# Router logits split into high and low accumulation phases, with the second unit's mixing moved later in the prologue

A Trainium2 kernel in raw Bass, reviewed for correctness before it was run.

## The reference

~~~python
import numpy as np
import jax
import jax.numpy as jnp
def _softmax(x, axis=-1):
    return jax.nn.softmax(x, axis=axis)
def _gelu(x):
    return jax.nn.gelu(x, approximate=True)
def _silu(x):
    return jax.nn.silu(x)
def _sigmoid(x):
    return jax.nn.sigmoid(x)
def _layernorm(x, axis=-1, eps=1e-05):
    m = jnp.mean(x, axis=axis, keepdims=True)
    v = jnp.var(x, axis=axis, keepdims=True)
    return (x - m) / jnp.sqrt(v + eps)
def _scatter_add(tgt, idx, src, axis=0):
    return tgt.at[idx].add(src)
def _segment_sum(src, seg, n):
    return jax.ops.segment_sum(src, seg, n)
kernel_name = 'mk_xattn_ffn_d1_seqx_r8_09ea27'
def setup_inputs(seed: int=0):
    np.random.seed(seed)
    _w = jnp.asarray
    def _rec_inputs():
        import jax
        import jax.numpy as jnp
        _rk = jax.random.key(seed)
        x = 0.0001212 + 1 * jax.random.normal(jax.random.fold_in(_rk, 1), (16, 64, 256), jnp.float32)
        _lenS = 64 - jax.random.randint(jax.random.fold_in(_rk, 7), (16,), 0, max(1, 64 // 4) + 1, jnp.int32)
        _lenS2 = 64 - jax.random.randint(jax.random.fold_in(_rk, 8), (16,), 0, max(1, 64 // 4) + 1, jnp.int32)
        _ctx_2048P = jax.random.normal(jax.random.fold_in(_rk, 11), (16, 16, 256), jnp.float32)
        _ctx_2048c = jax.random.dirichlet(jax.random.fold_in(_rk, 511), 0.3 * jnp.ones((16,), jnp.float32), (16, 64))
        _ctx_2048t = jnp.einsum('bsk,bkd->bsd', _ctx_2048c, _ctx_2048P)
        _ctx_2048t = _ctx_2048t * jax.lax.rsqrt(jnp.mean(jnp.square(_ctx_2048t)) + 1e-12) * 0.953939
        ctx_2048 = 0.000173663 + 1.0001 * (_ctx_2048t + 0.3 * jax.random.normal(jax.random.fold_in(_rk, 611), (16, 64, 256), jnp.float32))
        return (x, ctx_2048)
    x, ctx_2048 = _rec_inputs()
    def _L0_xattn_setup():
        import jax, jax.numpy as jnp
        import numpy as np
        B_DIM, T_DIM, C_DIM = (16, 128, 256)
        def _wkv(w, u, k, v):
            Bn, Tn, Cn = k.shape
            NEG_INF = jnp.float32(-1e+38)
            def step(carry, kv_t):
                p, q, o = carry
                kt, vt = kv_t
                no = jnp.maximum(o, u + kt)
                A = jnp.exp(o - no)
                E = jnp.exp(u + kt - no)
                y = (A * p + E * vt) / (A * q + E)
                no2 = jnp.maximum(w + o, kt)
                A2 = jnp.exp(w + o - no2)
                E2 = jnp.exp(kt - no2)
                return ((A2 * p + E2 * vt, A2 * q + E2, no2), y)
            init = (jnp.zeros((Bn, Cn), k.dtype), jnp.zeros((Bn, Cn), k.dtype), jnp.full((Bn, Cn), NEG_INF, k.dtype))
            kT = jnp.moveaxis(k, 1, 0)
            vT = jnp.moveaxis(v, 1, 0)
            _, yT = jax.lax.scan(step, init, (kT, vT))
            return jnp.moveaxis(yT, 0, 1)
        key = jax.random.key(seed)
        k1, k2, k3, k4 = jax.random.split(key, 4)
        w = -jnp.exp(jax.random.normal(k1, (C_DIM,), jnp.float32))
        u = jax.random.normal(k2, (C_DIM,), jnp.float32)
        k = jax.random.normal(k3, (B_DIM, T_DIM, C_DIM), jnp.float32)
        v = jax.random.normal(k4, (B_DIM, T_DIM, C_DIM), jnp.float32)
        return {'B': B_DIM, 'T': T_DIM, 'C': C_DIM, 'w': w, 'u': u, 'k': k, 'v': v}
    _L0_xattn_all = _L0_xattn_setup()
    _L0_xattn_in = {k: v for k, v in _L0_xattn_all.items() if k in ('w', 'u')}
    del _L0_xattn_all
    def _L0_ffn_setup():
        import jax, jax.numpy as jnp
        import numpy as np
        HIDDEN = 256
        INTER = 96
        N_EXPERTS = 32
        TOP_K = 8
        key = jax.random.key(seed)
        k = jax.random.split(key, 5)
        s = 1.0 / np.sqrt(HIDDEN)
        return {'hidden_states': jax.random.normal(k[0], (1, 128, HIDDEN), jnp.float32), 'gate_w': jax.random.normal(k[1], (HIDDEN, N_EXPERTS), jnp.float32) * s, 'w_gate': jax.random.normal(k[2], (N_EXPERTS, HIDDEN, INTER), jnp.float32) * s, 'w_up': jax.random.normal(k[3], (N_EXPERTS, HIDDEN, INTER), jnp.float32) * s, 'w_down': jax.random.normal(k[4], (N_EXPERTS, INTER, HIDDEN), jnp.float32) * (1.0 / np.sqrt(INTER))}
    _L0_ffn_all = _L0_ffn_setup()
    _L0_ffn_in = {k: v for k, v in _L0_ffn_all.items() if k in ('gate_w', 'w_gate', 'w_up', 'w_down')}
    del _L0_ffn_all
    return {'x': x, 'ctx_2048': ctx_2048, 'L0_xattn_w': _L0_xattn_in['w'], 'L0_xattn_u': _L0_xattn_in['u'], 'L0_ffn_gate_w': _L0_ffn_in['gate_w'], 'L0_ffn_w_gate': _L0_ffn_in['w_gate'], 'L0_ffn_w_up': _L0_ffn_in['w_up'], 'L0_ffn_w_down': _L0_ffn_in['w_down']}
def reference(x, ctx_2048, L0_xattn_w, L0_xattn_u, L0_ffn_gate_w, L0_ffn_w_gate, L0_ffn_w_up, L0_ffn_w_down):
    import jax
    import jax.numpy as jnp
    def _L0_xattn_ref(B, T, C, w, u, k, v):
        import jax, jax.numpy as jnp
        import numpy as np
        B_DIM, T_DIM, C_DIM = (16, 128, 256)
        def _wkv(w, u, k, v):
            Bn, Tn, Cn = k.shape
            NEG_INF = jnp.float32(-1e+38)
            def step(carry, kv_t):
                p, q, o = carry
                kt, vt = kv_t
                no = jnp.maximum(o, u + kt)
                A = jnp.exp(o - no)
                E = jnp.exp(u + kt - no)
                y = (A * p + E * vt) / (A * q + E)
                no2 = jnp.maximum(w + o, kt)
                A2 = jnp.exp(w + o - no2)
                E2 = jnp.exp(kt - no2)
                return ((A2 * p + E2 * vt, A2 * q + E2, no2), y)
            init = (jnp.zeros((Bn, Cn), k.dtype), jnp.zeros((Bn, Cn), k.dtype), jnp.full((Bn, Cn), NEG_INF, k.dtype))
            kT = jnp.moveaxis(k, 1, 0)
            vT = jnp.moveaxis(v, 1, 0)
            _, yT = jax.lax.scan(step, init, (kT, vT))
            return jnp.moveaxis(yT, 0, 1)
        return _wkv(w, u, k, v)
    def _L0_ffn_ref(hidden_states, gate_w, w_gate, w_up, w_down):
        import jax, jax.numpy as jnp
        import numpy as np
        HIDDEN = 256
        INTER = 96
        N_EXPERTS = 32
        TOP_K = 8
        B, S, H = hidden_states.shape
        E = gate_w.shape[1]
        x = hidden_states.reshape(-1, H)
        T = x.shape[0]
        K = TOP_K
        P = T * K
        C = 2 * (P // E)
        probs = jax.nn.softmax(x @ gate_w, axis=-1)
        w, sel = jax.lax.top_k(probs, K)
        w = w / jnp.sum(w, axis=-1, keepdims=True)
        flat_e = sel.reshape(-1)
        flat_t = jnp.repeat(jnp.arange(T), K)
        flat_w = w.reshape(-1)
        order = jnp.argsort(flat_e)
        se = flat_e[order]
        start = jnp.searchsorted(se, jnp.arange(E))
        pos = jnp.arange(P) - start[se]
        slot = jnp.where(pos < C, se * C + pos, E * C)
        slot_pair = jnp.full((E * C,), P, dtype=jnp.int32).at[slot].set(order.astype(jnp.int32), mode='drop')
        t_slot = jnp.concatenate([flat_t, jnp.array([T])])[slot_pair]
        w_slot = jnp.concatenate([flat_w, jnp.zeros((1,), flat_w.dtype)])[slot_pair]
        x_pad = jnp.concatenate([x, jnp.zeros((1, H), x.dtype)], axis=0)
        xg = x_pad[t_slot].reshape(E, C, H)
        g = jnp.einsum('ech,ehi->eci', xg, w_gate)
        u = jnp.einsum('ech,ehi->eci', xg, w_up)
        y = jnp.einsum('eci,eih->ech', jax.nn.silu(g) * u, w_down).reshape(E * C, H)
        out = jnp.zeros((T + 1, H), x.dtype).at[t_slot].add(w_slot[:, None] * y)
        return out[:T].reshape(B, S, H)
    x = x + _L0_xattn_ref(16, 64, 256, L0_xattn_w, L0_xattn_u, _layernorm(x, axis=-1), ctx_2048)
    x = x + _L0_ffn_ref(_layernorm(x, axis=-1), L0_ffn_gate_w, L0_ffn_w_gate, L0_ffn_w_up, L0_ffn_w_down)
    return x
_drawn_inputs = setup_inputs
def setup_inputs(seed=0):
    import zlib
    import numpy as np
    out = dict(_drawn_inputs(seed))
    spreads = {}
    factors = {}
    for name, (base, spread) in spreads.items():
        noise = np.random.default_rng([zlib.crc32(name.encode()), seed]).standard_normal(out[name].shape)
        drawn = base * np.exp(spread * noise) if base else spread * noise
        out[name] = jnp.asarray(drawn.astype(out[name].dtype))
    for name, factor in factors.items():
        out[name] = (out[name] * factor).astype(out[name].dtype)
    return out
~~~

## The kernel before

This version passed the check below.

Parts that the change does not touch are left out, as marked.

~~~python
from contextlib import ExitStack
import concourse.bass as bass
from concourse import mybir
F32 = mybir.dt.float32
F32R = mybir.dt.float32r
BF16 = mybir.dt.bfloat16
ALU = mybir.AluOpType
ACT = mybir.ActivationFunctionType
AX = mybir.AxisListType
P = 128
TOP = 8
EPS = 1e-5
LIMIT = 60.0
class Chain:
    def __init__(self, engine, sem):
        self.engine, self.sem, self.count, self.turn = engine, sem, 0, None
    def add(self, instruction):
        self.count += 1
        instruction.then_inc(self.sem, 1)
        return self.count if self.turn is None else self.turn * self.per_turn + self.count
    def wait(self, value):
        self.engine.wait_ge(self.sem, value)
    def link(self, instruction):
        self.wait(self.add(instruction))
    def enter(self, turn, per_turn):
        self.turn, self.per_turn, self.entered = turn, per_turn, self.count
    def leave(self, turns):
# ... lines 28 to 30 left out
class Unit:
    def __init__(self, n, tile, tiles, slot, norms, capped, by_log=False):
        self.n, self.tile, self.tiles, self.slot = n, tile, tiles, slot
        self.first_norm, self.second_norm = norms or (None, None)
# ... lines 35 to 38 left out
def program(nc, x, ctx_in, decay, bonus, gate_w, w_gate, w_up, w_down, out):
    NB, S, C = x.shape
    E, _, INTER = w_gate.shape
    T = NB * S
    TILES = T // P
    HALF = T // 2
    HT = TILES // 2
    KT = C // P
    BPT = P // S
    NT = 2
    CAP = 2 * (T * TOP // E)
    FT = E * INTER // P
    EG = 4
    GT = EG * INTER // P
    GF = EG * INTER
    QI = P // EG
    GROUPS = E // EG
    assert GT * P == GF and GT * QI == INTER and CAP >= HALF and KT == 2 and GROUPS % 2 == 0
    PART = KT * GF
# ... lines 58 to 64 left out
    with ExitStack() as stack:
        def sb(name, shape, dt=F32):
            return stack.enter_context(nc.sbuf_tensor(name, shape, dt))
        def sem(name):
            return stack.enter_context(nc.semaphore(name))
# ... lines 70 to 103 left out
        PAIRS = BPT * KT
# ... lines 105 to 127 left out
        bank = [stack.enter_context(nc.psum_tensor(f"bank{i}", [P, 512], F32)) for i in range(8)]
# ... lines 129 to 179 left out
        LATER = range(2, 2 + HT)
# ... lines 181 to 188 left out
        TURNS = GROUPS // 2
        TURN_STEPS = 2 * GT
        PASSES = (0, 1)
        WHOLE = (None,)
        FIRST_STEPS = GROUPS * GT + TURN_STEPS
        ALL_STEPS = FIRST_STEPS + GROUPS * GT
        FIRST_SPREADS = GROUPS + 2
        CYCLE = 5
# ... lines 197 to 266 left out
        def _(pool):
# ... lines 268 to 297 left out
            def keep_low(u):
                pool.wait_ge(h_lo_ready, u.n + 1)
                pool.tensor_copy(h_lo[:, :, bass.ds(u.tile * P, P)], tile_lo[:].bitcast(F32)).then_inc(h_lo_kept, 1)
            for u in first_units:
                power(u, u.first_norm)
            pool.wait_ge(gate_hi_ready, 1)
            pool.tensor_tensor(gate_lo[:], gate_sb[:], gate_hi[:].bitcast(F32), ALU.subtract).then_inc(gate_ready, 1)
            split_low(0, 0, 0)
            power(first, first.second_norm)
# ... lines 307 to 310 left out
            def product_low(n, k, p):
# ... lines 312 to 314 left out
                pool.tensor_tensor(t_lo[k % 2][:, c], t_sb[:, c], t_hi[k % 2][:, c].bitcast(F32), ALU.subtract).then_inc(t_lo_ready, 1)
            def turn(half, it, passes, beside={}, split=(1, 2), leave_last=False, tiles=None):
                for p in passes:
                    for k in range(TURN_STEPS):
# ... lines 319 to 349 left out
        def _(act):
# ... lines 351 to 377 left out
            def norm_apply(u, src, ready, norm):
                act.wait_ge(rstd_ready, norm + 1)
                row = u.norm_slot(norm)
                for t in range(u.tiles):
                    tile = u.tile + t
                    last = nc.scalar.activation(normed[row][:, t, :], src[:, bass.ds(tile, 1), :] if u.slot == 2 else src[:, tile, :],
                                                ACT.Identity, bias=offset[row][:, t:t + 1], scale=rstd[row][:, t:t + 1])
                last.then_inc(ready, 1)
# ... lines 386 to 397 left out
            def take_h(u):
                act.wait_ge(h_turned, u.n + 1)
                cols = u.tiles * P
                fr = h_ps[u.slot][:, 0:KT * cols].rearrange("p (k t) -> p k t", k=KT)
                if u.slot < 2:
                    at = u.tile * P
                    nc.scalar.activation(h_hi[:, :, at:at + cols], fr, ACT.Copy).then_inc(h_hi_ready, 1)
                else:
                    nc.scalar.activation(tile_hi[:], fr, ACT.Copy).then_inc(h_hi_ready, 1)
                    act.wait_ge(h_hi_ready, u.n + 1)
                    nc.scalar.activation(h_hi[:, :, bass.ds(u.tile * P, P)], tile_hi[:].bitcast(F32), ACT.Copy).then_inc(h_hi_kept, 1)
            def route_exps(u):
                act.wait_ge(max_ready, u.n + 1)
# ... lines 411 to 414 left out
            def take_route(u):
                act.wait_ge(parts_turned, u.n + 1)
                cols = u.tiles * P
                fr = parts_ps[u.slot][0:3 * E, 0:cols]
                nc.scalar.activation(route[:, bass.ds(u.tile * P, cols)], fr, ACT.Copy).then_inc(route_ready, 1)
            def widen(u):
                act.wait_ge(mask_ready, u.n + 1)
                for t in range(u.tiles):
                    last = nc.scalar.activation(wide[u.slot][1][:, t], chosen[:, u.tile + t, EG:2 * EG, None].to_broadcast([P, EG, QI]), ACT.Copy)
                last.then_inc(widened, 1)
            def fetch_silu(n):
# ... lines 426 to 432 left out
            nc.scalar.preload_act_table_set("natural_log_exp_and_others")
            norm_x(first)
            decay_factors(NT, factors[0])
            bonus_gain()
            exps(first)
            norm_x(second)
            exps(second)
            invert(first)
            act.wait_ge(gate_landed, 16)
            nc.scalar.activation(gate_hi[:], gate_sb[:], ACT.Copy).then_inc(gate_hi_ready, 1)
            for part in range(3):
                split_high(0, part, 0)
            decay_factors(1, factors[1])
            split_high(1, 0, 1)
            norm_h(first)
            invert(second)
            take_h(first)
            for part in range(1, 3):
                split_high(1, part, 1)
            route_exps(first_routed)
            def step(n, k, p, between=(), tiles=None):
                c = columns(p)
# ... lines 455 to 463 left out
                nc.scalar.activation(t_hi[k % 2][:, c], t_sb[:, c], ACT.Copy).then_inc(t_hi_ready, 1)
            def turn(half, it, passes, beside={}, split=(1, 2), tiles=None):
                for p in passes:
                    for k in range(TURN_STEPS):
                        step(steps_before(half, it) + (p or 0) * TURN_STEPS + k, k, p, beside.get((p or 0, k), []), tiles and (lambda: tiles(it, k)))
                        ahead = k // GT + 1
                        if ahead in split and p in (None, ahead - 1):
                            split_high(ahead % 2, k % GT, pair_before(half, it) * 2 + ahead, steps_of_last_user(half, it, ahead))
            third = later(2)
            turn(0, 0, PASSES, {(0, 2): [lambda: norm_h(second), lambda: widen(first_routed)],
                                (0, 3): [lambda: take_h(second), lambda: norm_x(third)],
                                (0, 4): [lambda: route_exps(second_routed), lambda: exps(third), lambda: fetch_silu(0)],
                                (1, 0): [lambda: widen(second_routed)],
                                (1, 1): [spread_experts],
                                (1, 2): [lambda: take_route(first_routed)],
                                (1, 4): [lambda: take_route(second_routed)]}, split=(2,))
            def tiles_beside(it, k):
                at, back, routed, front = cycle(it, k)
                if at == 0 and back.n > LATER[0]:
                    take_route(later_routed(back.n - 1))
                elif at == 1:
# ... lines 485 to 493 left out
            for it in range(1, TURNS):
                turn(0, it, WHOLE, tiles=tiles_beside, split=(1, 2) if it < TURNS - 1 else (1,))
            turn(1, 0, WHOLE, {(0, 2): [lambda: take_route(later_routed(LATER[-1]))]}, split=(2,))
            with act.Fori(1, TURNS - 1) as it:
                turn(1, it, WHOLE)
            turn(1, TURNS - 1, WHOLE, split=(1,))
        @block.tensor
        def _(pe):
            def turn_kv(u):
                if u is first:
                    pe.wait_ge(consts_ready, 1)
                pe.wait_ge(k_normed, u.n + 1)
                if u.slot < 2:
                    context = ctx_sb[:, u.tile:u.tile + u.tiles, :]
                else:
                    pe.wait_ge(tile_landed, (u.n - 1) * 16)
                    pe.wait_ge(h_normed, u.n)
                    context = ctx_tile[:]
                for to, src, turned in ((k_ps[u.slot], normed[u.slot][:], k_turned), (v_ps[u.slot], context, v_turned)):
                    if turned is v_turned and u.slot < 2:
                        pe.wait_ge(ctx_landed[u.slot], 16)
                    for t in range(u.tiles):
                        rows = src[:, t, :].rearrange("p (c k) -> p k c", k=KT)
                        for k in range(KT):
                            at = (k * u.tiles + t) * P
                            last = nc.tensor.transpose(to[:, at:at + P], rows[:, k, :], ident[:])
                    last.then_inc(turned, 1)
            def turn_mixed(u):
                pe.wait_ge(mixed_ready, u.n + 1)
                for t in range(u.tiles):
                    for k in range(KT):
                        at = (t * KT + k) * P
                        last = nc.tensor.transpose(mixed_ps[u.slot][:, at:at + P],
                                                   mixed[u.slot][:, (k * u.tiles + t) * P:(k * u.tiles + t + 1) * P], ident[:])
                last.then_inc(mixed_turned, 1)
            def turn_h(u):
                pe.wait_ge(h_normed, u.n + 1)
                if u.slot == 2:
                    pe.wait_ge(route_ready, u.n)
                    if isinstance(u.n, int) and u.n == 2:
                        pe.wait_ge(counted, 1)
                for t in range(u.tiles):
                    rows = normed[u.norm_slot(u.second_norm)][:, t, :].rearrange("p (c k) -> p k c", k=KT)
                    for k in range(KT):
                        at = (k * u.tiles + t) * P
                        last = nc.tensor.transpose(h_ps[u.slot][:, at:at + P], rows[:, k, :], ident[:])
                last.then_inc(h_turned, 1)
            def logits(u):
                if u.slot == 1:
                    pe.wait_ge(mask_ready, 1)
                if u is first_routed:
                    pe.wait_ge(gate_ready, 1)
                pe.wait_ge(h_hi_ready, u.n + 1)
                pe.wait_ge(h_lo_ready, u.n + 1)
                for t in range(u.tiles):
                    if u.slot < 2:
                        cols = slice((u.tile + t) * P, (u.tile + t + 1) * P)
                        hi, lo = h_hi[:, :, cols], h_lo[:, :, cols]
                    else:
                        hi, lo = tile_hi[:], tile_lo[:]
                    terms = [(a, b, k) for k in range(KT) for a, b in ((hi, gate_hi), (hi, gate_lo), (lo, gate_hi))]
                    for n, (a, b, k) in enumerate(terms):
                        last = nc.tensor.matmul(logits_ps[u.slot][:, t * E:(t + 1) * E], a[:, k, :], b[:, k, :],
                                                start=(n == 0), stop=(n == len(terms) - 1))
                last.then_inc(logits_ready, 1)
            def first_counts():
                pe.wait_ge(mask_ready, 2)
                pe.wait_ge(consts_ready, 2)
                chosen = [mask[slot][:, t, :] for slot in range(2) for t in range(NT)]
                for n, m in enumerate(chosen):
                    last = nc.tensor.matmul(first_counts_ps, ones_bf[:], m, start=(n == 0), stop=(n == len(chosen) - 1))
                last.then_inc(ranks_ready, 1)
            def ranks(u):
                pe.wait_ge(mask_ready, u.n + 1)
                nc.tensor.matmul(ranks_ps[:, 0:E], earlier[:], mask[u.slot][:, 0, :], start=True, stop=True)
                nc.tensor.matmul(ranks_ps[:, E:2 * E], ones_bf[:], mask[u.slot][:, 0, :], start=True, stop=True).then_inc(ranks_ready, 1)
            def turn_parts(u):
                pe.wait_ge(parts_ready, u.n + 1)
                if u.slot < 2:
                    pe.wait_ge(counted, 1)
                    pe.wait_ge(route_ready, u.n)
                to = parts_ps[u.slot]
                for t in range(u.tiles):
                    last = nc.tensor.transpose(to[0:3 * E, t * P:(t + 1) * P], parts[u.slot][:, t, :], ident_bf[:])
                last.then_inc(parts_turned, 1)
            def project(n, half, p, part, slot, j, group):
                c, tokens = columns(p), tokens_of(half, p)
                ps, ready = ((g_ps(j), g_ready), (u_ps(j), u_ready))[part]
                if part == 0 and (not isinstance(n, int) or n >= 2):
                    pe.wait_ge(t_ready, n)
                elif part == 1 and (not isinstance(n, int) or n >= 1):
                    pe.wait_ge(s_ready, n)
                if j == 0:
                    pe.wait_ge(w_hi_ready, group * 3 + (part + 1))
                    pe.wait_ge(w_lo_ready, group * 3 + (part + 1))
                terms = [(w, h, k) for k in range(KT) for w, h in ((whi, h_hi), (whi, h_lo), (wlo, h_hi))]
                for i, (w, h, k) in enumerate(terms):
                    last = nc.tensor.matmul(ps[:, c], up_weight(w, slot, part, k, j), h[:, k, tokens],
                                            start=(i == 0), stop=(i == len(terms) - 1))
                last.then_inc(ready, 1)
            def weights(n, half, p, slot, group, fresh=False):
                pe.wait_ge(t1_ready, n + 1)
                def turn_wide(t, w):
                    return nc.tensor.transpose(w_ps[:, t * P:(t + 1) * P], w.rearrange("p e i -> p (e i)"), ident[:])
                if p is not None:
                    pe.wait_ge(widened if slot else wide_ready, p + 1)
# ... lines 600 to 605 left out
                tiles = HT - fresh
                last = nc.tensor.matmul(w_ps[:, 0:tiles * P], spread[:].rearrange("p e i -> p (e i)")[:, group * P:(group + 1) * P],
                                        route[:, half * HALF:half * HALF + tiles * P], start=True, stop=True)
                if fresh:
                    pe.wait_ge(last_weighed, 1)
                    last = turn_wide(HT - 1, wide[0][0][:, 0])
                last.then_inc(w_turned, 1)
            def down(n, p, slot, j, odd, group, last=False):
                if j == 0:
                    pe.wait_ge(w_hi_ready, group * 3 + 3)
                    pe.wait_ge(w_lo_ready, group * 3 + 3)
                pe.wait_ge(t_hi_ready, n + 2)
                tiles = range(HT) if p is None else range(p * NT, (p + 1) * NT)
                def product(t, a, b, stop=False):
                    at = (t - tiles[0]) * P
                    return nc.tensor.matmul(y_tile(t), a[odd][:, at:at + P], down_weight(b, slot, j), start=False, stop=stop)
                for t in tiles:
                    product(t, t_hi, whi)
                    product(t, t_hi, wlo)
                pe.wait_ge(t_lo_ready, n + 2)
                for t in tiles:
                    done = product(t, t_lo, whi, last and t % NT == NT - 1)
                    if last and t == NT - 1:
                        done.then_inc(y_ready, 1)
                done.then_inc(down_done, 1)
            def keep_clock(count):
                for i in range(count):
                    nc.tensor.matmul(bank[6][:], zeros_bf[:, 0:P], zeros_bf[:], start=(i == 0), stop=(i == count - 1))
            def start_sum(m):
                nc.tensor.matmul(y_ps[m][:], zeros_bf[:, 0:P], zeros_bf[:], start=True, stop=False)
            def turn(half, it, passes, beside={}, after={}, tiles=None):
                first_turn = it == 0
                last_turn = half == 1 and it == TURNS - 1
                group = pair_before(half, it) * 2
                for p in passes:
                    for k in range(TURN_STEPS):
                        n = steps_before(half, it) + (p or 0) * TURN_STEPS + k
                        slot, j = k // GT, k % GT
                        started = half == 0 and first_turn and p == 0 and k == 0
                        if not started:
                            project(n, half, p, 1, slot, j, group + slot)
                        if tiles:
                            tiles[0](it, k)
                        if j == 0:
                            weights(n, half, p, slot, first_group(half, it) + slot, fresh=half == 1 and first_turn and k == 0)
                        if started:
                            pass
                        elif k < TURN_STEPS - 1:
                            project(n + 1, half, p, 0, (k + 1) // GT, (k + 1) % GT, group + (k + 1) // GT)
                        elif p == 0:
                            project(n + 1, half, 1, 0, 0, 0, group)
                        elif half == 0 and it == TURNS - 1:
                            pe.wait_ge(h_hi_kept, HT)
                            pe.wait_ge(h_lo_kept, HT)
# ... lines 660 to 664 left out
                        if tiles:
                            tiles[1](it, k)
                        if half == 0 and first_turn and k == 0:
                            start_sum(p)
                        if half and first_turn and k == 1:
                            pe.wait_ge(out_ready, 2)
                            for m in range(HT // NT):
                                start_sum(m)
                        if k > 0:
                            down(n - 1, p, (k - 1) // GT, (k - 1) % GT, (k - 1) % 2, group + (k - 1) // GT)
                        elif p == 1:
                            down(n - 1, 0, 1, GT - 1, 1, None)
                        elif half or not first_turn:
                            down(n - 1, 1 if half == 0 and it == 1 else None, 1, GT - 1, 1, None, last=half == 1 and first_turn)
                        for stage in after.get((p or 0, k), []):
                            stage()
                        if tiles:
                            tiles[2](it, k)
            pe.sem_inc(down_done, 2)
            pe.wait_ge(consts_ready, 1)
            keep_clock(10)
            for u in first_units:
                turn_kv(u)
            pe.wait_ge(inv_ready, 1)
            keep_clock(3)
            turn_mixed(first)
            keep_clock(14)
            turn_h(first)
            keep_clock(5)
            logits(first_routed)
            project(0, 0, 0, 0, 0, 0, 0)
            project(0, 0, 0, 1, 0, 0, 0)
            turn_mixed(second)
            project(1, 0, 0, 0, 0, 1, 0)
            third = later(2)
            turn(0, 0, PASSES, {(0, 3): [lambda: logits(second_routed), lambda: turn_kv(third)],
                                (1, 0): [first_counts],
                                (1, 1): [lambda: turn_parts(first_routed)],
                                (1, 3): [lambda: turn_parts(second_routed)],
                                (1, 5): [lambda: turn_mixed(third)]},
                 {(0, 2): [lambda: turn_h(second)]})
            def tiles_within(it, k):
                at, _, routed, _ = cycle(it, k)
                if at == 2:
                    logits(routed)
            def tiles_beside(it, k):
                at, back, routed, front = cycle(it, k)
                if at == 0 and back.n > LATER[0]:
                    turn_parts(later_routed(back.n - 1))
                elif at == 1:
                    turn_h(back)
                elif at == (3 if front else 2):
                    ranks(routed)
            def tiles_after(it, k):
                at, _, routed, front = cycle(it, k)
                if at == 1 and front:
                    turn_kv(front)
                elif at == 4:
                    turn_mixed(front)
            for it in range(1, TURNS):
                turn(0, it, WHOLE, tiles=(tiles_within, tiles_beside, tiles_after))
            turn(1, 0, WHOLE, {(0, 1): [lambda: turn_parts(later_routed(LATER[-1]))]})
            for it in range(1, TURNS - 1):
                turn(1, it, WHOLE)
            turn(1, TURNS - 1, WHOLE)
            down(ALL_STEPS - 1, None, 1, GT - 1, 1, None, last=True)
        @block.vector
        def _(dve):
# ... lines 733 to 745 left out
            def norm_stats(src, *units):
                rows = [u.norm_slot(u.first_norm if src is x_sb else u.second_norm) for u in units]
                for u, row in zip(units, rows):
                    for t in range(u.tiles):
                        last = nc.vector.bn_stats(stats[row][:, t, :], src[:, u.tile + t, :])
                link_settled(last)
                for u, row in zip(units, rows):
# ... lines 753 to 795 left out
            def fractions(u, q_done, p_done):
# ... lines 797 to 800 left out
                for now, before, done in (den, num) if s < 2 else (num, den):
                    chain.wait(done)
                    for k in range(KT):
                        rows = slice(k * per, (k + 1) * per)
                        last = nc.vector.scalar_tensor_tensor(out=now[:, rows, 1:], in0=now[:, rows, 1:], scalar=gain[:, k:k + 1],
                                                              in1=before[:, rows, 0:S - 1], op0=ALU.mult, op1=ALU.add)
                    if u.by_log and done is q_done:
                        last.then_inc(den_ready, 1)
                    else:
                        latest = chain.add(last)
                return latest
            def invert(u, done):
                chain.wait(done)
                link(nc.vector.reciprocal(inv[u.slot][:], den_ps[u.slot]))
            in_sums = {}
            def all_sums(u):
                in_sums[u.slot] = sums(u)
            def all_fractions(u):
                in_sums[u.slot] = fractions(u, *in_sums[u.slot])
            def end_sums(u):
                invert(u, in_sums[u.slot])
            def fractions_and_inverse(u):
                all_fractions(u)
                end_sums(u)
            def refine(u):
                s = u.slot
                dve.wait_ge(inv_ready, u.n + 1)
                link(nc.vector.tensor_tensor(den_ps[s], den_ps[s], inv[s][:], ALU.mult))
                link(nc.vector.scalar_tensor_tensor(out=inv[s][:], in0=den_ps[s], scalar=2.0, in1=inv[s][:],
                                                    op0=ALU.subtract, op1=ALU.mult))
            def mix(u):
                s = u.slot
                nc.vector.tensor_tensor(by_row(mixed[s])[:, :, 1:], num_ps[s][:, :, 1:], inv[s][:][:, :, 1:],
                                        ALU.mult).then_inc(mixed_ready, 1)
            def add_mixed(*units):
                for u in units:
                    dve.wait_ge(mixed_turned, u.n + 1)
                    for t in range(u.tiles):
                        y = mixed_ps[u.slot][:, t * C:(t + 1) * C].rearrange("p (k c) -> p c k", k=KT)
                        last = nc.vector.tensor_tensor(x1[:, u.tile + t, :].rearrange("p (c k) -> p c k", k=KT),
                                                       x_sb[:, u.tile + t, :].rearrange("p (c k) -> p c k", k=KT), y,
                                                       ALU.subtract if u.by_log else ALU.add)
                link_settled(last)
            def stats_h(u):
                norm_stats(x1, u)
            def h_low(u):
                dve.wait_ge(h_hi_ready, u.n + 1)
                cols = slice(u.tile * P, (u.tile + u.tiles) * P) if u.slot < 2 else None
                fr = h_ps[u.slot][:, 0:KT * u.tiles * P].rearrange("p (k t) -> p k t", k=KT)
                hi, lo = (h_hi[:, :, cols], h_lo[:, :, cols]) if u.slot < 2 else (tile_hi[:], tile_lo[:])
                nc.vector.tensor_tensor(lo, fr, hi.bitcast(F32), ALU.subtract).then_inc(h_lo_ready, 1)
            def largest(u):
                dve.wait_ge(logits_ready, u.n + 1)
                n = slice(0, u.tiles)
                nc.vector.tensor_reduce(neg_max[u.slot][:, n], wts[u.slot], AX.X, ALU.max, negate=True).then_inc(max_ready, 1)
            def choose(u):
                dve.wait_ge(expd_ready, u.n + 1)
                settle()
                n = slice(0, u.tiles)
                for t in range(u.tiles):
                    last = nc.vector.max(top[u.slot][:, t, :], wts[u.slot][:, t, :])
# ... lines 862 to 870 left out
                else:
# ... lines 872 to 876 left out
                    last.then_inc(wide_ready, 1)
            def normalise(u, to):
                for t in range(u.tiles):
                    last = nc.vector.scalar_tensor_tensor(out=to[:, t, :], in0=wts[u.slot][:, t, :],
                                                          scalar=top_sum[u.slot][:, 1, t:t + 1], in1=mask[u.slot][:, t, :],
                                                          op0=ALU.mult, op1=ALU.mult)
                last.then_inc(mask_ready, 1)
                dve.wait_ge(mask_ready, u.n + 1)
            def keep_chosen(u):
                normalise(u, chosen[:, u.tile:u.tile + u.tiles, :])
            def weigh_last(u):
                last_first = first_group(1, 0) * EG
# ... lines 889 to 893 left out
            def weigh(u):
                s, n = u.slot, slice(0, u.tiles)
                if u.slot < 2:
                    weights = chosen[:, u.tile:u.tile + u.tiles, :]
                else:
                    weights = wts[s][:, n, :]
                    if u.n < LATER[-1]:
                        dve.wait_ge(ranks_ready, u.n)
                        link(nc.vector.tensor_tensor(rank[:, 0, :], ranks_ps[:, 0:E], counts[:], ALU.add))
                    link(nc.vector.scalar_tensor_tensor(out=weights, in0=rank[:, n, :], scalar=float(CAP),
                                                        in1=weights, op0=ALU.is_lt, op1=ALU.mult))
                    link(nc.vector.tensor_tensor(counts[:], counts[:], ranks_ps[:, E:2 * E], ALU.add))
                part = [parts[s][:, n, i * E:(i + 1) * E] for i in range(3)]
                link(nc.vector.tensor_copy(part[0], weights))
                link(nc.vector.tensor_tensor(rest[s][:, n, :], weights, part[0], ALU.subtract))
                link(nc.vector.tensor_copy(part[1], rest[s][:, n, :]))
                nc.vector.tensor_tensor(part[2], rest[s][:, n, :], part[1], ALU.subtract).then_inc(parts_ready, 1)
            def count_first(_):
                dve.wait_ge(ranks_ready, 1)
                nc.vector.tensor_copy(counts[:], first_counts_ps).then_inc(counted, 1)
            for u in first_units:
                stats_x(u)
            bonus_parts()
            sums_done = sums(first)
            fractions(first, *sums_done)
            weighed = begin_sums(second)
            refine(first)
            mix(first)
            q_done = scan_keys(second)
            add_mixed(first)
            stats_h(first)
            p_done = scan_values(second, weighed)
            fractions(second, q_done, p_done)
            h_low(first)
            refine(second)
            largest(first_routed)
            mix(second)
            choose(first_routed)
            add_mixed(second)
            def step(n, k, p, spreads):
                c = columns(p)
                dve.wait_ge(w_turned, spreads)
                dve.wait_ge(s_ready, n + 1)
                dve.wait_ge(t_ready, n + 1)
                nc.vector.tensor_tensor(t1_sb[:, c], w_ps[:, c], s_sb[:, c], ALU.mult).then_inc(t1_ready, 1)
                dve.wait_ge(t1_ready, n + 2)
                dve.wait_ge(u_ready, n + 1)
                dve.wait_ge(t_hi_ready, n + 1)
                dve.wait_ge(t_lo_ready, n + 1)
                nc.vector.tensor_tensor(t_sb[:, c], u_ps(k)[:, c], t1_sb[:, c], ALU.mult).then_inc(t_ready, 1)
            def turn(half, it, passes, beside={}, tiles=None):
                for p in passes:
                    for k in range(TURN_STEPS):
                        step(steps_before(half, it) + (p or 0) * TURN_STEPS + k, k, p,
                             spreads_before(half, it) + (p or 0) * 2 + k // GT + 1)
                        for stage, u in beside.get((p or 0, k), []):
                            stage(u)
                        if tiles:
                            tiles(it, k)
            def add_output(half, q):
                for t in range(q * NT, (q + 1) * NT):
                    rows = x1[:, half * HT + t, :]
                    last = nc.vector.tensor_tensor(rows, rows, y_tile(t), ALU.add)
                last.then_inc(out_ready, 1)
            def first_output(q):
                if q:
                    dve.wait_ge(down_done, FIRST_STEPS + 2)
                else:
                    dve.wait_ge(y_ready, 1)
                add_output(0, q)
            third = later(2)
            turn(0, 0, PASSES, {(0, 0): [(stats_h, second), (keep_chosen, first_routed)],
                                (0, 1): [(stats_x, third)],
                                (0, 2): [(h_low, second)],
                                (0, 3): [(largest, second_routed)],
                                (0, 4): [(choose, second_routed), (keep_chosen, second_routed)],
                                (0, 5): [(weigh, first_routed)],
                                (1, 0): [(count_first, None), (all_sums, third)],
                                (1, 1): [(weigh, second_routed)],
                                (1, 2): [(all_fractions, third)],
                                (1, 3): [(end_sums, third)],
                                (1, 4): [(mix, third)]})
            def tiles_beside(it, k):
                at, back, routed, front = cycle(it, k)
                if at == 0:
                    add_mixed(back)
                    stats_h(back)
                    if front:
                        stats_x(front)
                elif at == 1:
                    h_low(back)
                elif at == 2:
                    largest(routed)
                    choose(routed)
                    if front:
                        all_sums(front)
# ... lines 990 to 996 left out
            for it in range(1, TURNS):
                turn(0, it, WHOLE, tiles=tiles_beside)
            turn(1, 0, WHOLE, {(0, 0): [(weigh, later_routed(LATER[-1])), (first_output, 0), (first_output, 1)]})
            with dve.Fori(1, TURNS - 1) as it:
                turn(1, it, WHOLE)
            turn(1, TURNS - 1, WHOLE)
            dve.wait_ge(t_hi_ready, ALL_STEPS + 1)
            dve.wait_ge(t_lo_ready, ALL_STEPS)
# ... lines 1005 to 1010 left out
_INS = ['x', 'ctx_2048', 'L0_xattn_w', 'L0_xattn_u', 'L0_ffn_gate_w', 'L0_ffn_w_gate', 'L0_ffn_w_up', 'L0_ffn_w_down']
_OUTS = [((16, 64, 256), 'float32')]
def kernel(**inputs):
# ... lines 1014 to 1016 left out
    from concourse.bass_utils import run_bass_kernel_spmd as _run
    nc = _bacc.Bacc("TRN2", target_bir_lowering=False, num_devices=1)
    arrays, args = {}, []
    for name in _INS:
        a = _np.ascontiguousarray(inputs[name])
        arrays[f"in_{name}_dram"] = a
        args.append(nc.dram_tensor(f"in_{name}_dram", a.shape, _mybir.dt.from_np(a.dtype), kind="ExternalInput").ap())
    for i, (shape, dtype) in enumerate(_OUTS):
        dt = _mybir.dt.from_np(_np.dtype(dtype))
        args.append(nc.dram_tensor(f"out_{i}_dram", shape, dt, kind="ExternalOutput").ap())
    program(nc, *args)
    r = _run(nc, [arrays], core_ids=[0])
    got = tuple(r.results[0][f"out_{i}_dram"] for i in range(len(_OUTS)))
    return got[0]
~~~

## The change

The change shortens the prologue's critical path to the first routing decision. `logits` now zeroes its PSUM region with one starting matmul and accumulates the products of the high half of h as soon as `h_hi_ready` arrives. It waits for `h_lo_ready` only before the low-half products. The second unit's refinement is split around `largest(first_routed)`, and `choose(first_routed)` runs ahead of `mix(second)`. `turn_mixed(second)` and `add_mixed(second)` move into the first turn, so PE can start `project(1, ...)` sooner, and `keep_clock(5)` before `logits(first_routed)` becomes `keep_clock(3)`.

~~~diff
--- before.py
+++ after.py
@@ -543,19 +543,25 @@
                     pe.wait_ge(mask_ready, 1)
                 if u is first_routed:
                     pe.wait_ge(gate_ready, 1)
                 pe.wait_ge(h_hi_ready, u.n + 1)
+                def operands(t):
+                    if u.slot == 2:
+                        return tile_hi[:], tile_lo[:]
+                    cols = slice((u.tile + t) * P, (u.tile + t + 1) * P)
+                    return h_hi[:, :, cols], h_lo[:, :, cols]
+                to = logits_ps[u.slot]
+                nc.tensor.matmul(to, zeros_bf[:, 0:P], zeros_bf[:, 0:u.tiles * E], start=True, stop=False)
+                for t in range(u.tiles):
+                    hi, _ = operands(t)
+                    for g, k in ((g, k) for k in range(KT) for g in (gate_hi, gate_lo)):
+                        nc.tensor.matmul(to[:, t * E:(t + 1) * E], hi[:, k, :], g[:, k, :], start=False, stop=False)
                 pe.wait_ge(h_lo_ready, u.n + 1)
                 for t in range(u.tiles):
-                    if u.slot < 2:
-                        cols = slice((u.tile + t) * P, (u.tile + t + 1) * P)
-                        hi, lo = h_hi[:, :, cols], h_lo[:, :, cols]
-                    else:
-                        hi, lo = tile_hi[:], tile_lo[:]
-                    terms = [(a, b, k) for k in range(KT) for a, b in ((hi, gate_hi), (hi, gate_lo), (lo, gate_hi))]
-                    for n, (a, b, k) in enumerate(terms):
-                        last = nc.tensor.matmul(logits_ps[u.slot][:, t * E:(t + 1) * E], a[:, k, :], b[:, k, :],
-                                                start=(n == 0), stop=(n == len(terms) - 1))
+                    _, lo = operands(t)
+                    for k in range(KT):
+                        last = nc.tensor.matmul(to[:, t * E:(t + 1) * E], lo[:, k, :], gate_hi[:, k, :],
+                                                start=False, stop=(t == u.tiles - 1 and k == KT - 1))
                 last.then_inc(logits_ready, 1)
             def first_counts():
                 pe.wait_ge(mask_ready, 2)
                 pe.wait_ge(consts_ready, 2)
@@ -689,16 +695,16 @@
             keep_clock(3)
             turn_mixed(first)
             keep_clock(14)
             turn_h(first)
-            keep_clock(5)
+            keep_clock(3)
             logits(first_routed)
             project(0, 0, 0, 0, 0, 0, 0)
             project(0, 0, 0, 1, 0, 0, 0)
-            turn_mixed(second)
             project(1, 0, 0, 0, 0, 1, 0)
             third = later(2)
-            turn(0, 0, PASSES, {(0, 3): [lambda: logits(second_routed), lambda: turn_kv(third)],
+            turn(0, 0, PASSES, {(0, 0): [lambda: turn_mixed(second)],
+                                (0, 3): [lambda: logits(second_routed), lambda: turn_kv(third)],
                                 (1, 0): [first_counts],
                                 (1, 1): [lambda: turn_parts(first_routed)],
                                 (1, 3): [lambda: turn_parts(second_routed)],
                                 (1, 5): [lambda: turn_mixed(third)]},
@@ -821,12 +827,14 @@
                 invert(u, in_sums[u.slot])
             def fractions_and_inverse(u):
                 all_fractions(u)
                 end_sums(u)
-            def refine(u):
+            def begin_refine(u):
                 s = u.slot
                 dve.wait_ge(inv_ready, u.n + 1)
                 link(nc.vector.tensor_tensor(den_ps[s], den_ps[s], inv[s][:], ALU.mult))
+            def end_refine(u):
+                s = u.slot
                 link(nc.vector.scalar_tensor_tensor(out=inv[s][:], in0=den_ps[s], scalar=2.0, in1=inv[s][:],
                                                     op0=ALU.subtract, op1=ALU.mult))
             def mix(u):
                 s = u.slot
@@ -916,21 +924,22 @@
             bonus_parts()
             sums_done = sums(first)
             fractions(first, *sums_done)
             weighed = begin_sums(second)
-            refine(first)
+            begin_refine(first)
+            end_refine(first)
             mix(first)
             q_done = scan_keys(second)
             add_mixed(first)
             stats_h(first)
             p_done = scan_values(second, weighed)
             fractions(second, q_done, p_done)
             h_low(first)
-            refine(second)
+            begin_refine(second)
             largest(first_routed)
+            end_refine(second)
+            choose(first_routed)
             mix(second)
-            choose(first_routed)
-            add_mixed(second)
             def step(n, k, p, spreads):
                 c = columns(p)
                 dve.wait_ge(w_turned, spreads)
                 dve.wait_ge(s_ready, n + 1)
@@ -961,9 +970,9 @@
                 else:
                     dve.wait_ge(y_ready, 1)
                 add_output(0, q)
             third = later(2)
-            turn(0, 0, PASSES, {(0, 0): [(stats_h, second), (keep_chosen, first_routed)],
+            turn(0, 0, PASSES, {(0, 0): [(add_mixed, second), (stats_h, second), (keep_chosen, first_routed)],
                                 (0, 1): [(stats_x, third)],
                                 (0, 2): [(h_low, second)],
                                 (0, 3): [(largest, second_routed)],
                                 (0, 4): [(choose, second_routed), (keep_chosen, second_routed)],
~~~

## The check

The check is the build for the chip, then a run in the instruction-level simulator with its race detector on. The run must end, and the outputs must be finite and agree with the reference within bounds. The ways it can end:

A. it passes
B. a data race: two accesses to the same memory (SBUF, PSUM or DRAM) that nothing orders, a PSUM bank conflict among them
C. a semaphore race: a wait that different increments can meet, or an increment or clear that is not ordered with a wait and can change what the wait sees
D. deadlock or hang: instructions wait on each other for ever, whether the build finds the cycle, the simulator stops, or the run times out
E. NaN or inf turns up in an output or on the way
F. wrong values: finite, but they differ from the reference by more than the check allows
G. a read of memory that was never written or still holds another tile's data, or an access out of bounds
H. the build refuses the kernel: no space, an operand or instruction that the hardware rules do not allow, or a check of the builder such as low-precision accumulation
I. the chip stops the program with an error

## The review, before the run

**Accumulation group.** One `start=True` matmul over `to` writes zeros to all `u.tiles * E` columns, and every later product has `start=False`. Two tiles give 8 high and 4 low products, the same terms as before in another order. Only the last matmul stops the group. `start_sum` and `down` already use this idiom, bf16 zeros included. No other PE group runs between start and stop. The width of `to` is hidden, but `largest` reduces the matching view into `u.tiles` columns, so it should fit.

**Deadlock.** DVE now runs `begin_refine(second)`, `largest`, `end_refine`, `choose`, `mix(second)`, step 0, then `add_mixed(second)`.
- PE reaches `turn_mixed(second)` after `weights`, which needs `wide_ready >= 1` from `choose`.
- Step 0 needs only `w_turned`, silu and the projections, so PE and DVE form no cycle.
- ACT's `norm_h(second)` sits at (0,2), and PE's `turn_h(second)` follows step (0,2). Both come after `add_mixed` and `stats_h`.

**Semaphore counts.** `mixed_ready`, `mixed_turned`, `logits_ready`, `wide_ready` and `mask_ready` keep the same increments per unit.

**SBUF.** `inv` and `mixed` keep their order through `link` and `mixed_ready`. `add_mixed(second)` still precedes `stats_h(second)`.

**PSUM reuse in the prologue.** `project(1, ...)` and `weights` no longer follow the wait on `mixed_ready >= 2`. They are safe only if `g_ps(1)` and `w_ps` avoid the banks of `den_ps[1]` and `num_ps[1]`. The bank table is not shown, so this stays a secondary doubt.

**Least trusted place: `logits` for slot 2 against `h_low`.** The old code waited for both `h_hi_ready` and `h_lo_ready` before PE wrote anything. `h_low` is the DVE read of `h_ps[u.slot]`, and its completion is `h_lo_ready`. Now the zero matmul and four high products run on `h_hi_ready` alone. That same increment releases `h_low`, through `dve.wait_ge(h_hi_ready, u.n + 1)`. The two are therefore unordered and must use different banks.

The visible waits allow the eight banks to be counted for the steady half-0 turns:
- `project` waits `s_ready, n` before u(n) and `t_ready, n` before g(n), and the banks are indexed by j modulo `GT = 3`. This implies a rotation of three full 512-column banks.
- `w_ps` takes `HT * P = 512` columns, one bank.
- y takes four tiles of 256 columns, two banks.
- Two banks remain for all slot-2 work.

The front unit's k and v transposes take 256 columns each and fill one of those banks. They are written at `at == 1` and still live when `logits(routed)` runs at `at == 2`, so logits cannot sit there. `h_ps[2]` cannot sit there either, because `turn_kv(front)` follows `turn_h(back)` without waiting for `h_lo_ready`.

Both therefore fall in the last bank, alongside counts and parts. `turn_h` confirms that sharing with its slot-2 waits on `route_ready` and `counted`. The 256 h columns and 32 logits columns are disjoint bytes of one bank on all 128 partitions.

No other path orders the pair. At `at == 2`, PE has waited on `s_ready`, and earlier on `t_ready` and `t_hi_ready`/`t_lo_ready` values of earlier steps. `h_low(back)` comes after DVE's step at `at == 1`, and PE has not waited for its `h_lo_ready` or for any later DVE increment. PE will usually arrive late because `down`, `turn_kv` and `project` lie between, but that is timing, not order. The Trainium skill's PSUM page says a TensorE write and a VectorE access to one bank and quadrant collide even at disjoint columns.

For slots 0 and 1, `h_ps` is 512 columns. Slot 1 logits share slot 0's bank (the `mask_ready` wait), and `h_ps[1]` must avoid that bank. Slot 0 is undetermined.

**Numerics.** Only the fp32 summation order changes.

Chances: A 0.17, B 0.72, C 0.02, D 0.02, E 0.005, F 0.02, G 0.01, H 0.03, I 0.005.

Forecast: B

## The result

The version failed with a data race.

~~~text
PsumBankConflict: PSUM bank conflict (core 0): PE WRITE(bank7) and the earlier DVE READ(bank7) both use PSUM bank 7, partitions 0-31, and nothing orders them: the earlier instruction is DVE instruction #143 and engine PE is only synchronized with DVE instructions through #142. Two engines may not access one 2048-byte PSUM bank within the same 32-partition quadrant at the same time, reads included and whether or not their bytes overlap (here partitions 0-127 on DVE and 0-127 on PE): the bank is one single-ported RAM per partition and the hardware does not arbitrate. On trn2 the NEFF runs to completion and NRT reports TRAINIUM_NC_ERROR_TYPE_PSUM_COLLISION (NRT_EXEC_COMPLETED_WITH_ERR, code 1004), a colliding read can return corrupted data and a colliding Activation or DVE write is mostly dropped; measured for every pairing of a PE write, an Activation read or write and a DVE read or write in one block, clean across quadrants and across banks. Order the two with a semaphore wait, or put them on different banks. (neuron-cc's scheduler fences such pairs, in a pass concourse does not run; Tile serializes the accesses to each PSUM bank.)
Prior Instruction I-3341 : DVE TensorTensor wait:S[h_hi_ready]>=3 out=[dt.float32r@tile_lo_set:[[256, 128], [1, 256]]] in=[dt.float32@bank7_set:[[512, 128], [1, 256]], dt.float32@tile_hi_set:[[256, 128], [1, 256]]] op=AluOpType.subtract  update:S[h_lo_ready]++1
Current Instruction I-1648 :  PE Matmult wait:S[h_hi_ready]>=3 out=[dt.float32@bank7_set+256:[[512, 128], [1, 32]]] in=[dt.bfloat16@zeros_bf_set:[[512, 128], [1, 32]], dt.bfloat16@zeros_bf_set:[[512, 128], [1, 128]]] start_tensor_calc=True stop_tensor_calc=False tile_size=(128, 128) tile_position=(0, 0) 
~~~

## The repair

A later version passed the same check. Against the failing version:

~~~diff
--- before.py
+++ after.py
@@ -544,24 +544,27 @@
                 if u is first_routed:
                     pe.wait_ge(gate_ready, 1)
                 pe.wait_ge(h_hi_ready, u.n + 1)
                 def operands(t):
                     if u.slot == 2:
                         return tile_hi[:], tile_lo[:]
                     cols = slice((u.tile + t) * P, (u.tile + t + 1) * P)
                     return h_hi[:, :, cols], h_lo[:, :, cols]
                 to = logits_ps[u.slot]
+                if u.slot == 2:
+                    pe.wait_ge(h_lo_ready, u.n + 1)
                 nc.tensor.matmul(to, zeros_bf[:, 0:P], zeros_bf[:, 0:u.tiles * E], start=True, stop=False)
                 for t in range(u.tiles):
                     hi, _ = operands(t)
                     for g, k in ((g, k) for k in range(KT) for g in (gate_hi, gate_lo)):
                         nc.tensor.matmul(to[:, t * E:(t + 1) * E], hi[:, k, :], g[:, k, :], start=False, stop=False)
-                pe.wait_ge(h_lo_ready, u.n + 1)
+                if u.slot < 2:
+                    pe.wait_ge(h_lo_ready, u.n + 1)
                 for t in range(u.tiles):
                     _, lo = operands(t)
                     for k in range(KT):
                         last = nc.tensor.matmul(to[:, t * E:(t + 1) * E], lo[:, k, :], gate_hi[:, k, :],
                                                 start=False, stop=(t == u.tiles - 1 and k == KT - 1))
                 last.then_inc(logits_ready, 1)
             def first_counts():
                 pe.wait_ge(mask_ready, 2)
                 pe.wait_ge(consts_ready, 2)
~~~

## Which parts matter

Each of these was run through the same check:

- only the part of the repair at lines 553 to 553 (from `nc.tensor.matmul(to, zeros_bf[:, 0:P], zeros_bf[:, 0:u.tiles * E], sta`) of the failing version: passed the check
- only the part of the repair at lines 558 to 558 (from `pe.wait_ge(h_lo_ready, u.n + 1)`) of the failing version: failed with a data race, as before

## Why

The fault is in `logits` for units in slot 2. The change moved `pe.wait_ge(h_lo_ready, u.n + 1)` below the first PE writes to `logits_ps[u.slot]`. It left only `pe.wait_ge(h_hi_ready, u.n + 1)` in front of `nc.tensor.matmul(to, zeros_bf[:, 0:P], zeros_bf[:, 0:u.tiles * E], start=True, stop=False)`.

The removed order protected a bank as well as an operand. In `h_low`, the DVE subtract reads `h_ps[u.slot]`, and its completion is reported by `h_lo_ready`. While PE waited for `h_lo_ready` before its first write, that read was finished. After the change, that wait comes only before the low products, too late for the zeroing and high-half writes.

The order of events for the reported pair:
- Both instructions carry `wait:S[h_hi_ready]>=3`. Since the wait value is `u.n + 1`, this is the unit with `u.n == 2`, the first of `LATER`.
- ACT's copy into `tile_hi` in `take_h` raises `h_hi_ready`. That one increment releases both DVE and PE.
- DVE runs `h_low`: it reads 256 columns of bank 7 and the tile `tile_hi`, writes `tile_lo`, then increments `h_lo_ready`.
- PE runs the zeroing matmul of `logits`: 32 columns (`u.tiles * E` with one tile) of bank 7 at `+256`, on 128 partitions.

PE is synchronized with DVE only through instruction #142, and the read is #143. Nothing that PE waited for before the matmul implies that the read is done. The bank and quadrants are shared, so the checker reports a conflict even for disjoint columns.

The part of the repair at line 553 adds, under `if u.slot == 2:`, a wait for `h_lo_ready` before the zeroing matmul. It passed the check alone. It is a real cure: the awaited increment is attached to the `h_low` instruction itself, so the read has completed before PE writes the bank. The cost is that slot 2 gives up its early start on the high products.

The part at line 558 puts the later wait under `if u.slot < 2:`. It failed alone with a data race, as it must, because it adds no order before the zeroing matmul. Alone it even leaves slot 2 with no `h_lo_ready` wait in `logits`. Together with line 553 it only drops a wait that is already met.

The moved `turn_mixed(second)` and `add_mixed(second)`, the split `refine`, the reordered `choose`, the shorter `keep_clock` and the single zero-started group all stay in the repaired version, which passes. They are not the cause.

Slots 0 and 1 keep the early start and pass. Their `h_ps` and `logits_ps` are therefore probably in different banks, but the bank table is among the lines left out. Which earlier wait carried PE as far as #142 is not shown either.

## On a chip

Yes, where the two instructions access the bank at the same time. The Trainium skill's PSUM page says a TensorE write and a VectorE read of one bank and quadrant raise `PSUM_COLLISION` (status 1004), with no arbitration, and that the colliding read mostly returns wrong data. Here that could corrupt `tile_lo`, which feeds the low products and `h_lo`. How often the two would overlap in this kernel on a chip was not run.

## The review in hindsight

The review named the fault and the letter. The deciding step was to ask what the old early wait ordered besides its operand: "`h_low` is the DVE read of `h_ps[u.slot]`, and its completion is `h_lo_ready`." It then noted that the same `h_hi_ready` increment releases both sides.

With the bank table left out, it counted the eight banks from the visible waits and widths. It concluded that `h_ps[2]` and the slot-2 logits share the last bank with 256 and 32 columns. The tool message confirms the shared bank, bank 7, and both widths. The sharing was an inference until then, although the slot-2 waits in `turn_h` on `route_ready` and `counted` already suggested that `h_ps[2]` shares its bank with the counts and parts.

Its secondary doubt, whether `project(1, ...)` and `weights` reuse the banks of the second unit's sums without the wait on `mixed_ready`, did not come true: the repaired version keeps that order and passes. On the open question of slot 0, the same run keeps the early start there and reports no conflict.

## What to carry to other kernels

When a wait moves later, list everything it ordered: the operand it names, and also the accesses of the signalling instruction, and of those its signal implies are done, to memory or a PSUM bank that the waiting engine is about to access. One semaphore increment that releases two engines does not order them against each other. Check the PSUM accesses of two engines by bank and quadrant, not by column, because the PSUM page of the Trainium skill says two engines' accesses to disjoint columns of one bank and quadrant still collide when they overlap in time. When one code path serves several slots, repeat the check for each slot's bank layout.
